# A change to a kernel

A Trainium2 kernel in raw Bass. Each change is traced through the code before it is run; then its result is given, and at the end why.

## The inputs

From the reference program:

~~~python
kernel_name = 'mk_lm_tower_d1_tok_ids2048_r4_478724'
~~~

The reference program's inputs, by name, type and shape:

~~~text
x: int32 [32, 512]
L0_tok_emb_table: float32 [50257, 128]
L0_tok_conv_w: float32 [128, 128, 3]
L0_tok_conv_b: float32 [128]
L0_tok_spos0: float32 [128, 128]
L0_tok_spos1: float32 [128, 128]
L0_attn_w_qkv: float32 [1536, 512]
L0_attn_b_qkv: float32 [1536]
L0_attn_w_out: float32 [512, 512]
L0_attn_b_out: float32 [512]
L0_ffn_weight: float32 [512, 512]
L0_ffn_bias: float32 [512]
~~~

## The kernel

This version passes the check below. Parts that the changes do not touch are left out, as marked.

~~~python
from contextlib import ExitStack
import concourse.bass as bass
from concourse import mybir
ALU = mybir.AluOpType
ACT = mybir.ActivationFunctionType
F32 = mybir.dt.float32
F16 = mybir.dt.float16
I32 = mybir.dt.int32
AX_X = mybir.AxisListType.X
P = 128
T = 512
NT = T // P
PAD = 2
# ... lines 14 to 19 stand in the diff
LN1_STEPS = 10
LN2_STEPS = 4
def lm_tower(nc, ids, emb, pos, conv_w, conv_b, spos0, spos1, w_qkv, b_qkv, w_out_t, b_out, w_ffn_t, b_ffn, out):
    B = out.shape[0]
    ctx = ExitStack()
    with ctx:
        def sb(name, shape, dt=F32):
            return ctx.enter_context(nc.sbuf_tensor(name, shape, dt))
        def sem(name):
            return ctx.enter_context(nc.semaphore(name))
        ids_sb = sb("ids_sb", [P, B * NT], I32)
        ident = sb("ident", [P, P])
        ones = sb("ones", [P, P])
        pos_sb = sb("pos_sb", [P, NT, P])
# ... lines 34 to 39 stand in the diff
        w_ffn_sb = sb("w_ffn_sb", [P, NT, T])
        b_out_sb = sb("b_out_sb", [P, T])
        b_ffn_sb = sb("b_ffn_sb", [P, T])
        b_wide = sb("b_wide", [P, 2, NT, P])
        m_hi = sb("m_hi", [P, NT, T], F16)
        m_lo = sb("m_lo", [P, NT, T], F16)
# ... lines 46 to 52 stand in the diff
        attn_bias = sb("attn_bias", [P, T])
        wsum = sb("wsum", [P, 1])
        wscale = sb("wscale", [P, 3])
# ... lines 56 to 58 left out
        ch_max = sb("ch_max", [P, 2, NT])
        ch_sum = sb("ch_sum", [P, 2, NT])
        ch_rcp = sb("ch_rcp", [P, 2, NT])
# ... lines 62 to 69 stand in the diff
        rstd1 = sb("rstd1", [P, 4, NT])
        n = sb("n", [P, NT, T])
        junk = sb("junk", [P, T])
        row_term = sb("row_term", [P, NT])
        nt_hi = sb("nt_hi", [P, NT, T], F16)
        nt_lo = sb("nt_lo", [P, NT, T], F16)
        q_hi = sb("q_hi", [P, NT, T], F16)
        q_lo = sb("q_lo", [P, NT, T], F16)
        v_hi = sb("v_hi", [P, NT, T], F16)
        v_lo = sb("v_lo", [P, NT, T], F16)
# ... lines 80 to 85 left out
        pt_hi = sb("pt_hi", [P, NT, NT, P], F16)
        pt_lo = sb("pt_lo", [P, NT, NT, P], F16)
# ... lines 88 to 90 left out
        mv2 = sb("mv2", [P, NT, 2])
        rstd2 = sb("rstd2", [P, 4, NT])
        n2 = sb("n2", [P, NT, T])
# ... lines 94 to 99 stand in the diff
        tp = [ctx.enter_context(nc.psum_tensor(f"tp{k}", [P, T], F32)) for k in range(2)]
        fr = [ctx.enter_context(nc.psum_tensor(f"fr{k}", [P, T], F32)) for k in range(2)]
        ids_loaded = sem("ids_loaded")
        tower_loaded = sem("tower_loaded")
        attn_loaded = sem("attn_loaded")
        out_loaded = sem("out_loaded")
        ffn_loaded = sem("ffn_loaded")
        ident_zeroed = sem("ident_zeroed")
# ... lines 108 to 113 stand in the diff
        bias_mm_ready = sem("bias_mm_ready")
        bias_ready = sem("bias_ready")
        abs_ready = sem("abs_ready")
        abs_total = sem("abs_total")
        tern_step = sem("tern_step")
        tern_ready = sem("tern_ready")
        idx_ready = sem("idx_ready")
        rows_gathered = sem("rows_gathered")
        xe_ready = sem("xe_ready")
        x_t_ready = sem("x_t_ready")
        h_x_ready = sem("h_x_ready")
# ... lines 125 to 131 stand in the diff
        ext_ready = sem("ext_ready")
        h_ext_ready = sem("h_ext_ready")
        ln1_step = sem("ln1_step")
        ln1_root = sem("ln1_root")
        n_scale_ready = sem("n_scale_ready")
        n_ready = sem("n_ready")
        row_term_ready = sem("row_term_ready")
        h_attn_ready = sem("h_attn_ready")
        nt_ready, nt_high, nt_split = sem("nt_ready"), sem("nt_high"), sem("nt_split")
# ... lines 141 to 158 left out
        def half(j):
            return slice(j * P, (j + 1) * P)
        block = ctx.enter_context(nc.Block())
        @block.sync
        def _(sp):
            sp.sem_inc(y_stored, 64)
            sp.dma_start(ids_sb[:, :], ids).then_inc(ids_loaded, 16)
            sp.dma_start(pos_sb[:, :, :], pos).then_inc(tower_loaded, 16)
            sp.dma_start(conv_w_sb[:, :, :], conv_w).then_inc(tower_loaded, 16)
# ... lines 168 to 178 stand in the diff
            sp.dma_start(b_out_sb[:, :], b_out.partition_broadcast(P)).then_inc(out_loaded, 16)
            sp.dma_start(w_ffn_sb[:, :, :], w_ffn_t.rearrange("(c p) t -> p c t", p=P)).then_inc(ffn_loaded, 16)
            sp.dma_start(b_ffn_sb[:, :], b_ffn.partition_broadcast(P)).then_inc(ffn_loaded, 16)
            with sp.Fori(0, B) as b:
                for j in range(NT):
                    sp.wait_ge(y_ready, 4 * b + (j + 5))
                    sp.dma_start(out[b, half(j), :], y[:, j, :]).then_inc(y_stored, 16)
            sp.wait_ge(y_stored, 64 * (B + 1))
# ... lines 187 to 193 stand in the diff
            nc.gpsimd.affine_select(out=ident[:, :], in_=ident[:, :], compare_op=ALU.not_equal, fill=1.0,
                                    base=0, pattern=[[-1, P]], channel_multiplier=1).then_inc(consts_ready, 1)
            pool.wait_ge(ids_loaded, 16)
            def take_ids(b):
                nc.gpsimd.tensor_copy(idx[:, :], ids_sb[:, bass.ts(b, NT)]).then_inc(idx_ready, 1)
            def gather():
                for c in range(NT):
                    nc.gpsimd.indirect_dma_start(
                        out=gathered_sb[:, c, :], out_offset=None, in_=emb,
# ... lines 203 to 209 stand in the diff
                for j in range(NT):
                    pool.wait_ge(h1_ready, 4 * b + (j + 1))
                    nc.gpsimd.tensor_tensor(out=h1_ffn[:, j, :], in0=h1[:, j, :], in1=b_ffn_sb[:, :],
                                            op=ALU.add).then_inc(h1_ffn_ready, 1)
# ... lines 214 to 217 left out
            pool.wait_ge(rows_gathered, 64)
# ... lines 219 to 221 left out
            pool.wait_ge(bias_ready, 4)
            pool.wait_ge(ffn_loaded, 32)
            def batch(b, more):
                pool.wait_ge(n_ready, 4 * b + 4)
# ... lines 226 to 240 left out
        def _(pe):
            def transpose4(dst, src, done):
                for c in range(NT):
                    last = nc.tensor.transpose(dst[:, half(c)], src(c), ident[:, :])
                last.then_inc(done, 1)
            def split_product(dst, a_hi, a_lo, b_hi, b_lo, done):
                for c in range(NT):
                    nc.tensor.matmul(dst[:, :], a_hi(c), b_hi(c), start=(c == 0), stop=False)
                    nc.tensor.matmul(dst[:, :], a_hi(c), b_lo(c), start=False, stop=False)
                    last = nc.tensor.matmul(dst[:, :], a_lo(c), b_hi(c), start=False, stop=(c == NT - 1))
# ... lines 251 to 280 stand in the diff
                transpose4(fr[bank], lambda c: n[:, c, half(j)], nt_ready)
            def queries(b, j, bank):
                pe.wait_ge(nt_split, 4 * b + 4)
                split_product(mm[bank], lambda c: m_hi[:, c, half(j)], lambda c: m_lo[:, c, half(j)],
                              lambda c: nt_hi[:, c, :], lambda c: nt_lo[:, c, :], q_ready)
            def values(b, j):
                if j >= 2:
                    pe.wait_ge(y_ready, 4 * b + 4)
                split_product(mm[j], lambda c: nt_hi[:, c, half(j)], lambda c: nt_lo[:, c, half(j)],
                              lambda c: vo_hi[:, c, :], lambda c: vo_lo[:, c, :], v_ready)
            def scores(b, j):
                pe.wait_ge(v_split, 4 * b + (j + 1))
                pe.wait_ge(q_split, 4 * b + 4)
                split_product(mm[j], lambda c: q_hi[:, c, half(j)], lambda c: q_lo[:, c, half(j)],
                              lambda c: nt_hi[:, c, :], lambda c: nt_lo[:, c, :], scores_ready)
            def prob_transpose(b, j, bank):
                pe.wait_ge(prob_ready, 4 * b + (j + 1))
                transpose4(tp[bank], lambda c: prob[:, j, half(c)], pt_ready)
            def attend(b, j):
                pe.wait_ge(pt_split, 4 * b + (j + 1))
                split_product(mm[j], lambda c: pt_hi[:, j, c, :], lambda c: pt_lo[:, j, c, :],
                              lambda c: v_hi[:, c, :], lambda c: v_lo[:, c, :], o_ready)
            def n2_transpose(b, j, bank):
                pe.wait_ge(n2_ready, 4 * b + (j + 1))
                transpose4(tp[bank], lambda c: n2[:, j, half(c)], n2t_ready)
            def ffn(b, j, bank):
                pe.wait_ge(n2t_split, 4 * b + (j + 1))
                for c in range(NT):
                    nc.tensor.matmul(mm[bank][:, :], n2t_hi[:, j, c, :], tern[:, c, :],
                                     start=(c == 0), stop=False)
# ... lines 311 to 332 stand in the diff
                    nc.tensor.matmul(tp[0][:, j:j + 1], w_qkv_sb[:, NT + c, half(j)], b_qkv_sb[:, c:c + 1],
                                     start=(c == 0), stop=(c == NT - 1))
            for c in range(NT):
# ... lines 336 to 371 stand in the diff
                values(b, 0)
                if tower:
                    x_transpose(f)
                    sel_transpose(f, 0)
                values(b, 1)
                if tower:
                    convolution(f)
                values(b, 2)
                if tower:
                    extension(f, 0)
                    conv_transpose(f)
                values(b, 3)
                scores(b, 0)
                if tower:
                    sel_transpose(f, 1)
                scores(b, 1)
                if tower:
                    extension(f, 1)
# ... lines 390 to 397 left out
                if tower:
                    pe.wait_ge(h_ext_ready, 2 * f + 2)
                    nt_transpose(f, 0, 0)
                    nt_transpose(f, 1, 1)
                attend(b, 2)
                if tower:
                    pe.wait_ge(nt_split, 4 * f + 2)
                    nt_transpose(f, 2, 0)
                    nt_transpose(f, 3, 1)
# ... lines 407 to 417 left out
                if tower:
# ... lines 419 to 421 left out
                if tower:
                    pe.wait_ge(q_split, 4 * f + 1)
                ffn(b, 1, 0)
                if tower:
# ... lines 426 to 430 left out
                if tower:
# ... lines 432 to 434 left out
                if tower:
# ... lines 436 to 440 left out
        def _(act):
            def high(dst, src, ready, ready_at, done, bias=None):
                act.wait_ge(ready, ready_at)
                if bias is None:
                    nc.scalar.activation(dst, src, ACT.Copy).then_inc(done, 1)
                else:
                    nc.scalar.activation(dst, src, ACT.Identity, bias=bias).then_inc(done, 1)
            def channel_exp(f, w):
                act.wait_ge(softpos_step, SOFTPOS_STEPS * (2 * f + w) + 2)
# ... lines 450 to 468 stand in the diff
                act.wait_ge(done, done_at)
                nc.scalar.activation(out_rs, out_ln, ACT.Exp, scale=-0.5).then_inc(done, 1)
            def ln1_guess(f):
                rsqrt_guess(rstd1[:, 0, :], rstd1[:, 1, :], mv1[:, :, 1], ln1_step, LN1_STEPS * f + 8,
# ... lines 473 to 476 left out
            def nt_half(f, j, bank):
                high(nt_hi[:, j, :], fr[bank][:, :], nt_ready, 4 * f + (j + 1), nt_high)
            def query_half(b, j, bank):
                high(q_hi[:, j, :], mm[bank][:, :], q_ready, 4 * b + (j + 1), q_high, bias=q_bias[:, j:j + 1])
            def value_half(b, j):
                high(v_hi[:, j, :], mm[j][:, :], v_ready, 4 * b + (j + 1), v_high)
            def score_exp(b, j):
                act.wait_ge(shift_step, 3 * (4 * b + j) + 3)
                nc.scalar.activation(prob[:, j, :], mm[j][:, :], ACT.Exp, bias=s_bias[:, j:j + 1], scale=SCALE,
                                     accum_out=p_sum[:, j:j + 1]).then_inc(prob_ready, 1)
            def prob_half(b, j, bank):
                high(pt_hi[:, j, :, :].rearrange("p c k -> p (c k)"), tp[bank][:, :],
                     pt_ready, 4 * b + (j + 1), pt_high)
            def n2_half(b, j, bank):
                high(n2t_hi[:, j, :, :].rearrange("p c k -> p (c k)"), tp[bank][:, :],
# ... lines 492 to 513 stand in the diff
            channel_exp(1, 0)
            def batch(b, tower, embed_next):
                f = b + 1
# ... lines 517 to 523 stand in the diff
                value_half(b, 2)
                if tower:
                    store_ext(f, 0)
                    channel_exp(f, 1)
# ... lines 528 to 534 stand in the diff
                    ln1_guess(f)
                score_exp(b, 2)
# ... lines 537 to 542 left out
                if tower:
                    nt_half(f, 0, 0)
                    nt_half(f, 1, 1)
                ln2_guess(b, 1)
                if tower:
                    nt_half(f, 2, 0)
                    nt_half(f, 3, 1)
                ln2_guess(b, 2)
                ln2_guess(b, 3)
                if tower:
                    query_half(f, 0, 0)
                n2_half(b, 0, 0)
                if tower:
                    query_half(f, 1, 1)
                n2_half(b, 1, 1)
                if tower:
                    query_half(f, 2, 3)
                n2_half(b, 2, 0)
                if tower:
# ... lines 562 to 570 left out
        def _(dve):
            def low(dst, src, hi, high_done, at, done, bias=None):
                dve.wait_ge(high_done, at)
                if bias is None:
                    nc.vector.tensor_tensor(out=dst, in0=src, in1=hi, op=ALU.subtract).then_inc(done, 1)
                else:
                    nc.vector.scalar_tensor_tensor(out=dst, in0=src, scalar=bias, in1=hi, op0=ALU.add,
                                                   op1=ALU.subtract).then_inc(done, 1)
# ... lines 579 to 585 stand in the diff
                at = SOFTPOS_STEPS * (2 * f + w)
                if w == 0:
                    dve.wait_ge(xe_ready, f + 1)
                    src = xe[:, :, :]
                else:
                    dve.wait_ge(conv_t_ready, f + 1)
                    src = fr[1][:, :].rearrange("p (c k) -> p c k", c=NT)
                nc.vector.reduce_max(ch_max[:, w, :], src, AX_X).then_inc(softpos_step, 1)
                dve.wait_ge(softpos_step, at + 1)
                nc.vector.tensor_tensor(out=shifted[:, :, :], in0=src,
                                        in1=ch_max[:, w, :].unsqueeze(2).to_broadcast([P, NT, P]),
                                        op=ALU.subtract).then_inc(softpos_step, 1)
            def channel_softmax(f, w):
                at = SOFTPOS_STEPS * (2 * f + w)
                dve.wait_ge(ch_exp_ready, 2 * f + (w + 1))
                nc.vector.reduce_sum(ch_sum[:, w, :], ch_exp[:, :, :], AX_X).then_inc(softpos_step, 1)
                dve.wait_ge(softpos_step, at + 3)
                nc.vector.reciprocal(ch_rcp[:, w, :], ch_sum[:, w, :]).then_inc(softpos_step, 1)
                dve.wait_ge(softpos_step, at + 4)
# ... lines 605 to 612 stand in the diff
                for j in range(NT):
                    nc.vector.bn_aggr(mv1[:, j, :], stats1[:, j, :]).then_inc(ln1_step, 1)
            def refine(r, var, root, root_at, step, at):
                dve.wait_ge(root, root_at)
                nc.vector.scalar_tensor_tensor(out=r[2], in0=var, scalar=LN_EPS, in1=r[1], op0=ALU.add,
                                               op1=ALU.mult).then_inc(step, 1)
                dve.wait_ge(step, at + 1)
                nc.vector.scalar_tensor_tensor(out=r[2], in0=r[2], scalar=-0.5, in1=r[1], op0=ALU.mult,
                                               op1=ALU.mult).then_inc(step, 1)
                dve.wait_ge(step, at + 2)
                return nc.vector.scalar_tensor_tensor(out=r[3], in0=r[2], scalar=1.5, in1=r[1], op0=ALU.add,
                                                      op1=ALU.mult)
            def ln1_scale(f):
                at = LN1_STEPS * f
                dve.wait_ge(ln1_step, at + 8)
                refine([rstd1[:, k, :] for k in range(4)], mv1[:, :, 1], ln1_root, 2 * f + 2, ln1_step, at + 8
                       ).then_inc(n_scale_ready, 1)
# ... lines 630 to 642 stand in the diff
            def nt_rest(f, j, bank):
                low(nt_lo[:, j, :], fr[bank][:, :], nt_hi[:, j, :], nt_high, 4 * f + (j + 1), nt_split)
            def query_rest(b, j, bank):
                low(q_lo[:, j, :], mm[bank][:, :], q_hi[:, j, :], q_high, 4 * b + (j + 1), q_split,
                    bias=q_bias[:, j:j + 1])
            def value_rest(b, j):
                low(v_lo[:, j, :], mm[j][:, :], v_hi[:, j, :], v_high, 4 * b + (j + 1), v_split)
            def score_shift(b, j):
                at = 3 * (4 * b + j)
                dve.wait_ge(scores_ready, 4 * b + (j + 1))
                if j == 0:
                    dve.wait_ge(row_term_ready, 4 * b + 4)
                nc.vector.reduce_max(s_max[:, j:j + 1], mm[j][:, :], AX_X).then_inc(shift_step, 1)
                dve.wait_ge(shift_step, at + 1)
                nc.vector.tensor_tensor(out=s_top[:, j:j + 1], in0=s_max[:, j:j + 1], in1=row_term[:, j:j + 1],
                                        op=ALU.add).then_inc(shift_step, 1)
                dve.wait_ge(shift_step, at + 2)
                nc.vector.tensor_scalar(s_bias[:, j:j + 1], row_term[:, j:j + 1], s_top[:, j:j + 1], SCALE,
                                        ALU.subtract, ALU.mult).then_inc(shift_step, 1)
            def prob_rest(b, j, bank):
                low(pt_lo[:, j, :, :].rearrange("p c k -> p (c k)"), tp[bank][:, :],
                    pt_hi[:, j, :, :].rearrange("p c k -> p (c k)"), pt_high, 4 * b + (j + 1), pt_split)
            def add_attention(b, j):
                if j == 0:
                    dve.wait_ge(h_attn_ready, 4 * b + 4)
# ... lines 668 to 671 left out
                nc.vector.scalar_tensor_tensor(out=h1[:, j, :], in0=mm[j][:, :], scalar=p_rcp[:, j:j + 1],
                                               in1=h_attn[:, j, :], op0=ALU.mult, op1=ALU.add
                                               ).then_inc(h1_ready, 1)
            def ln2_stats(b, j):
                at = LN2_STEPS * (4 * b + j)
                dve.wait_ge(h1_ready, 4 * b + (j + 1))
                nc.vector.bn_stats(stats2[:, j, :], h1[:, j, :]).then_inc(ln2_step, 1)
                dve.wait_ge(ln2_step, at + 1)
                nc.vector.memset(spare[:, :], 0.0)
                nc.vector.bn_aggr(mv2[:, j, :], stats2[:, j, :]).then_inc(ln2_step, 1)
            def ln2_normalise(b, j):
                at = LN2_STEPS * (4 * b + j)
                dve.wait_ge(ln2_step, at + 2)
                refine([rstd2[:, k, j:j + 1] for k in range(4)], mv2[:, j, 1:2],
                       ln2_root, 2 * (4 * b + j) + 2, ln2_step, at + 2).then_inc(n2_scale_ready, 1)
                dve.wait_ge(n2_scale_ready, 4 * b + (j + 1))
                nc.vector.tensor_scalar(n2[:, j, :], h1[:, j, :], mv2[:, j, 0:1], rstd2[:, 3, j:j + 1],
                                        ALU.subtract, ALU.mult).then_inc(n2_ready, 1)
            def n2_rest(b, j, bank):
                low(n2t_lo[:, j, :, :].rearrange("p c k -> p (c k)"), tp[bank][:, :],
                    n2t_hi[:, j, :, :].rearrange("p c k -> p (c k)"), n2t_high, 4 * b + (j + 1), n2t_split)
            def add_ffn(b, j, bank):
# ... lines 694 to 696 left out
                dve.wait_ge(f_ready, 4 * b + (j + 1))
                nc.vector.scalar_tensor_tensor(out=y[:, j, :], in0=mm[bank][:, :], scalar=wscale[:, 0:1],
# ... lines 699 to 745 stand in the diff
                                    ).then_inc(tern_step, 1)
            dve.wait_ge(tern_step, 2)
            nc.vector.tensor_scalar(wscale[:, 2:3], wscale[:, 1:2], -1.0, None, ALU.mult).then_inc(tern_step, 1)
# ... lines 749 to 778 stand in the diff
                if tower:
# ... lines 780 to 785 stand in the diff
                    ln1_stats(CEXT_BLK)
                    ln1_finish_stats(f)
# ... lines 788 to 814 stand in the diff
                ln2_stats(b, 3)
                if tower:
                    query_rest(f, 0, 0)
                n2_rest(b, 0, 0)
                ln2_normalise(b, 3)
                if tower:
                    query_rest(f, 1, 1)
                n2_rest(b, 1, 1)
                add_ffn(b, 0, 2)
                if embed_next:
                    embed(f + 1)
                    channel_shift(f + 1, 0)
                if tower:
                    query_rest(f, 2, 3)
# ... lines 829 to 835 stand in the diff
                if embed_next:
                    channel_softmax(f + 1, 0)
# ... lines 838 to 851 left out
def kernel(x, L0_tok_emb_table, L0_tok_conv_w, L0_tok_conv_b, L0_tok_spos0, L0_tok_spos1, L0_attn_w_qkv,
# ... lines 853 to 857 left out
    cols = [
# ... lines 859 to 866 left out
        ("b_qkv", np.asarray(L0_attn_b_qkv).reshape(3 * NT, P).T),
# ... lines 868 to 882 left out
~~~

## The check

Each version is built for the chip and then run in the instruction-level simulator with its race detector on. The run must end, and the outputs must be finite and agree with the reference within bounds. A version can fail by a data race, a semaphore race, a deadlock, NaN or inf, wrong values, a read of memory that it has not written, or a refusal by the build. The simulator fills memory that was never written with NaN and refuses most reads of bytes that still belong to an earlier tile.

## Change 1, to the kernel above

~~~diff
--- before.py
+++ after.py
@@ -14,6 +14,8 @@
 TAPS = 3
 LN_EPS = 1e-5
 W_EPS = 1e-10
+W_UP = 64.0
+SEL_UP = 1024.0
 SCALE = float(T) ** -0.5
 X_BLK, XEXT_BLK, CONV_BLK, CEXT_BLK = range(4)
 SOFTPOS_STEPS = 5
@@ -34,6 +36,10 @@
         conv_w_sb = sb("conv_w_sb", [P, TAPS, P])
         conv_b_sb = sb("conv_b_sb", [P, 1])
         spos_sb = sb("spos_sb", [P, 2, P])
+        conv_w_hi = sb("conv_w_hi", [P, TAPS, P], F16)
+        conv_w_lo = sb("conv_w_lo", [P, TAPS, P], F16)
+        spos_hi = sb("spos_hi", [P, 2, P], F16)
+        spos_lo = sb("spos_lo", [P, 2, P], F16)
         w_qkv_sb = sb("w_qkv_sb", [P, 3 * NT, T])
         b_qkv_sb = sb("b_qkv_sb", [P, 3 * NT])
         w_out_sb = sb("w_out_sb", [P, NT, T])
@@ -46,7 +52,6 @@
         vo_hi = sb("vo_hi", [P, NT, T], F16)
         vo_lo = sb("vo_lo", [P, NT, T], F16)
         tern = sb("tern", [P, NT, T], F16)
-        below = sb("below", [P, NT, T])
         q_bias = sb("q_bias", [P, NT])
         key_row = sb("key_row", [P, T])
         bqbk = sb("bqbk", [P, 1])
@@ -62,8 +67,11 @@
         shifted = sb("shifted", [P, NT, P])
         ch_exp = sb("ch_exp", [P, NT, P])
         sel = sb("sel", [P, NT, P])
-        sel_t = sb("sel_t", [P, T])
-        h = sb("h", [P, NT, PAD + T])
+        x_hi = sb("x_hi", [P, PAD + T], F16)
+        x_lo = sb("x_lo", [P, PAD + T], F16)
+        sel_hi = sb("sel_hi", [P, T], F16)
+        sel_lo = sb("sel_lo", [P, T], F16)
+        h = sb("h", [P, NT, T])
         h_attn = sb("h_attn", [P, NT, T])
         stats1 = sb("stats1", [P, NT, 6])
         mv1 = sb("mv1", [P, NT, 2])
@@ -94,6 +102,7 @@
         n2t_hi = sb("n2t_hi", [P, NT, NT, P], F16)
         n2t_lo = sb("n2t_lo", [P, NT, NT, P], F16)
         y = sb("y", [P, NT, T])
+        below = y
         ln_eps = sb("ln_eps", [P, 1])
         spare = sb("spare", [P, 1])
         mm = [ctx.enter_context(nc.psum_tensor(f"mm{k}", [P, T], F32)) for k in range(4)]
@@ -108,6 +117,8 @@
         consts_ready = sem("consts_ready")
         pads_zeroed = sem("pads_zeroed")
         wide_ready = sem("wide_ready")
+        small_high = sem("small_high")
+        small_split = sem("small_split")
         merged_ready = sem("merged_ready")
         merged_hi = sem("merged_hi")
         merged_split = sem("merged_split")
@@ -125,7 +136,9 @@
         softpos_step = sem("softpos_step")
         ch_exp_ready = sem("ch_exp_ready")
         sel_t_ready = sem("sel_t_ready")
-        sel_t_copied = sem("sel_t_copied")
+        sel_high = sem("sel_high")
+        sel_split = sem("sel_split")
+        x_split = sem("x_split")
         conv_ready = sem("conv_ready")
         h_conv_ready = sem("h_conv_ready")
         conv_t_ready = sem("conv_t_ready")
@@ -168,11 +181,12 @@
             sp.dma_start(conv_b_sb[:, :], conv_b).then_inc(tower_loaded, 16)
             sp.dma_start(spos_sb[:, 0, :], spos0).then_inc(tower_loaded, 16)
             sp.dma_start(spos_sb[:, 1, :], spos1).then_inc(tower_loaded, 16)
+            sp.dma_start(b_qkv_sb[:, :], b_qkv).then_inc(tower_loaded, 16)
             for part in range(2):
                 sp.dma_start(w_qkv_sb[:, part * NT:(part + 1) * NT, :],
                              w_qkv[part * T:(part + 1) * T, :].rearrange("(c p) t -> p c t", p=P)
                              ).then_inc(attn_loaded, 16)
-            sp.dma_start(b_qkv_sb[:, :], b_qkv).then_inc(attn_loaded, 16)
+            sp.wait_ge(rows_gathered, 64)
             sp.dma_start(w_qkv_sb[:, 2 * NT:, :],
                          w_qkv[2 * T:, :].rearrange("(c p) t -> p c t", p=P)).then_inc(out_loaded, 16)
             sp.dma_start(w_out_sb[:, :, :], w_out_t.rearrange("(c p) t -> p c t", p=P)).then_inc(out_loaded, 16)
@@ -187,7 +201,8 @@
         @block.gpsimd
         def _(pool):
             nc.gpsimd.memset(ident[:, :], 0.0).then_inc(ident_zeroed, 1)
-            nc.gpsimd.memset(h[:, :, 0:PAD], 0.0).then_inc(pads_zeroed, 1)
+            nc.gpsimd.memset(x_hi[:, 0:PAD], 0.0).then_inc(pads_zeroed, 1)
+            nc.gpsimd.memset(x_lo[:, 0:PAD], 0.0).then_inc(pads_zeroed, 1)
             nc.gpsimd.memset(ones[:, :], 1.0).then_inc(consts_ready, 1)
             nc.gpsimd.memset(ln_eps[:, :], LN_EPS).then_inc(consts_ready, 1)
             pool.wait_ge(ident_zeroed, 1)
@@ -203,7 +218,7 @@
                         in_offset=bass.IndirectOffsetOnAxis(ap=idx[:, c:c + 1], axis=0)
                     ).then_inc(rows_gathered, 16)
             def add_attention_bias(j):
-                nc.gpsimd.tensor_tensor(out=h_attn[:, j, :], in0=h[:, j, PAD:], in1=attn_bias[:, :],
+                nc.gpsimd.tensor_tensor(out=h_attn[:, j, :], in0=h[:, j, :], in1=attn_bias[:, :],
                                         op=ALU.add).then_inc(h_attn_ready, 1)
             def add_ffn_bias(b):
                 pool.wait_ge(y_ready, 4 * b + 4)
@@ -251,30 +266,30 @@
                 last.then_inc(done, 1)
             def x_transpose(f):
                 pe.wait_ge(xe_ready, f + 1)
-                pe.wait_ge(h_ext_ready, 2 * f)
                 transpose4(fr[0], lambda c: xe[:, c, :], x_t_ready)
             def sel_transpose(f, w):
                 pe.wait_ge(softpos_step, SOFTPOS_STEPS * (2 * f + (w + 1)))
-                if w == 0:
-                    pe.wait_ge(sel_t_copied, 2 * f)
                 transpose4(fr[1], lambda c: sel[:, c, :], sel_t_ready)
             def convolution(f):
-                pe.wait_ge(h_x_ready, f + 1)
+                pe.wait_ge(x_split, f + 1)
                 for k in range(TAPS):
-                    last = nc.tensor.matmul(fr[0][:, :], conv_w_sb[:, k, :], h[:, X_BLK, k:k + T],
-                                            start=(k == 0), stop=(k == TAPS - 1))
+                    nc.tensor.matmul(fr[0][:, :], conv_w_hi[:, k, :], x_hi[:, k:k + T], start=(k == 0), stop=False)
+                    nc.tensor.matmul(fr[0][:, :], conv_w_hi[:, k, :], x_lo[:, k:k + T], start=False, stop=False)
+                    last = nc.tensor.matmul(fr[0][:, :], conv_w_lo[:, k, :], x_hi[:, k:k + T],
+                                            start=False, stop=(k == TAPS - 1))
                 last.then_inc(conv_ready, 1)
             def conv_transpose(f):
                 pe.wait_ge(h_conv_ready, f + 1)
-                pe.wait_ge(sel_t_copied, 2 * f + 1)
-                transpose4(fr[1], lambda c: h[:, CONV_BLK, PAD + c * P:PAD + (c + 1) * P], conv_t_ready)
+                transpose4(fr[1], lambda c: h[:, CONV_BLK, half(c)], conv_t_ready)
             def extension(f, w):
-                pe.wait_ge(sel_t_copied, 2 * f + (w + 1))
+                pe.wait_ge(sel_split, 2 * f + (w + 1))
                 if w == 0:
                     pe.wait_ge(h_conv_ready, f + 1)
                 else:
                     pe.wait_ge(h_ext_ready, 2 * f + 1)
-                nc.tensor.matmul(fr[0][:, :], spos_sb[:, w, :], sel_t[:, :], start=True, stop=True
+                nc.tensor.matmul(fr[0][:, :], spos_hi[:, w, :], sel_hi[:, :], start=True, stop=False)
+                nc.tensor.matmul(fr[0][:, :], spos_hi[:, w, :], sel_lo[:, :], start=False, stop=False)
+                nc.tensor.matmul(fr[0][:, :], spos_lo[:, w, :], sel_hi[:, :], start=False, stop=True
                                  ).then_inc(ext_ready, 1)
             def nt_transpose(f, j, bank):
                 pe.wait_ge(n_ready, 4 * f + 4)
@@ -311,22 +326,31 @@
                     last = nc.tensor.matmul(mm[bank][:, :], n2t_lo[:, j, c, :], tern[:, c, :],
                                             start=False, stop=(c == NT - 1))
                 last.then_inc(f_ready, 1)
-            pe.wait_ge(consts_ready, 3)
-            pe.wait_ge(pads_zeroed, 1)
-            x_transpose(0)
-            pe.wait_ge(tower_loaded, 80)
-            sel_transpose(0, 0)
-            convolution(0)
-            extension(0, 0)
-            conv_transpose(0)
-            sel_transpose(0, 1)
-            extension(0, 1)
-            pe.wait_ge(attn_loaded, 48)
-            for j in range(NT):
+            def key_query_merge(j):
                 for c in range(NT):
                     last = nc.tensor.matmul(mm[j][:, :], w_qkv_sb[:, c, half(j)], w_qkv_sb[:, NT + c, :],
                                             start=(c == 0), stop=(c == NT - 1))
                 last.then_inc(merged_ready, 1)
+            def value_out_merge(j):
+                pe.wait_ge(merged_split, j + 1)
+                for c in range(NT):
+                    last = nc.tensor.matmul(mm[j][:, :], w_qkv_sb[:, 2 * NT + c, half(j)], w_out_sb[:, c, :],
+                                            start=(c == 0), stop=(c == NT - 1))
+                last.then_inc(merged_ready, 1)
+            pe.wait_ge(attn_loaded, 32)
+            key_query_merge(0)
+            pe.wait_ge(consts_ready, 3)
+            pe.wait_ge(pads_zeroed, 2)
+            x_transpose(0)
+            sel_transpose(0, 0)
+            key_query_merge(1)
+            pe.wait_ge(small_split, 2)
+            convolution(0)
+            key_query_merge(2)
+            extension(0, 0)
+            conv_transpose(0)
+            key_query_merge(3)
+            sel_transpose(0, 1)
             pe.wait_ge(wide_ready, 8)
             for j in range(NT):
                 for c in range(NT):
@@ -336,36 +360,34 @@
                 last = nc.tensor.matmul(tp[0][:, NT:NT + 1], b_wide[:, 0, c, :], b_qkv_sb[:, c:c + 1],
                                         start=(c == 0), stop=(c == NT - 1))
             last.then_inc(bias_mm_ready, 1)
+            extension(0, 1)
             for c in range(NT):
                 last = nc.tensor.matmul(tp[1][:, :], b_wide[:, 0, c, :], w_qkv_sb[:, c, :],
                                         start=(c == 0), stop=(c == NT - 1))
             last.then_inc(bias_mm_ready, 1)
             pe.wait_ge(out_loaded, 48)
-            for j in range(NT):
-                pe.wait_ge(merged_split, j + 1)
-                for c in range(NT):
-                    last = nc.tensor.matmul(mm[j][:, :], w_qkv_sb[:, 2 * NT + c, half(j)], w_out_sb[:, c, :],
-                                            start=(c == 0), stop=(c == NT - 1))
-                last.then_inc(merged_ready, 1)
+            value_out_merge(0)
+            value_out_merge(1)
             pe.wait_ge(h_ext_ready, 2)
+            nt_transpose(0, 0, 0)
+            nt_transpose(0, 1, 1)
+            value_out_merge(2)
+            pe.wait_ge(nt_split, 2)
+            nt_transpose(0, 2, 0)
+            nt_transpose(0, 3, 1)
+            value_out_merge(3)
+            pe.wait_ge(bias_ready, 3)
             for c in range(NT):
-                last = nc.tensor.matmul(fr[0][:, :], b_wide[:, 1, c, :], w_out_sb[:, c, :],
+                last = nc.tensor.matmul(tp[0][:, :], b_wide[:, 1, c, :], w_out_sb[:, c, :],
                                         start=(c == 0), stop=(c == NT - 1))
             last.then_inc(bias_mm_ready, 1)
             pe.wait_ge(abs_ready, 1)
-            pe.wait_ge(sel_t_copied, 2)
-            nc.tensor.matmul(fr[1][:, 0:1], ones[:, :], wsum[:, :], start=True, stop=True).then_inc(abs_total, 1)
-            pe.wait_ge(bias_ready, 4)
-            nt_transpose(0, 0, 0)
-            pe.wait_ge(tern_step, 1)
-            nt_transpose(0, 1, 1)
-            pe.wait_ge(nt_split, 2)
-            nt_transpose(0, 2, 0)
-            nt_transpose(0, 3, 1)
+            nc.tensor.matmul(tp[1][:, 0:1], ones[:, :], wsum[:, :], start=True, stop=True).then_inc(abs_total, 1)
             for j in range(NT):
                 pe.wait_ge(merged_split, NT + j + 1)
                 queries(0, j, j)
             pe.wait_ge(tern_ready, 1)
+            pe.wait_ge(bias_ready, 4)
             pe.wait_ge(q_split, 4)
             def batch(b, tower):
                 f = b + 1
@@ -450,19 +472,22 @@
                 nc.scalar.activation(ch_exp[:, :, :], shifted[:, :, :], ACT.Exp).then_inc(ch_exp_ready, 1)
             def store_x(f):
                 act.wait_ge(x_t_ready, f + 1)
-                act.wait_ge(h_attn_ready, 4 * f)
-                nc.scalar.activation(h[:, X_BLK, PAD:], fr[0][:, :], ACT.Copy).then_inc(h_x_ready, 1)
-            def store_sel(f, w):
+                nc.scalar.activation(x_hi[:, PAD:], fr[0][:, :], ACT.Copy)
+                if not isinstance(f, int):
+                    act.wait_ge(h_attn_ready, 4 * f)
+                nc.scalar.activation(h[:, X_BLK, :], fr[0][:, :], ACT.Copy).then_inc(h_x_ready, 1)
+            def sel_half(f, w):
                 act.wait_ge(sel_t_ready, 2 * f + (w + 1))
-                nc.scalar.activation(sel_t[:, :], fr[1][:, :], ACT.Copy).then_inc(sel_t_copied, 1)
+                nc.scalar.activation(sel_hi[:, :], fr[1][:, :], ACT.Copy, scale=SEL_UP).then_inc(sel_high, 1)
             def store_conv(f):
                 act.wait_ge(conv_ready, f + 1)
-                nc.scalar.activation(h[:, CONV_BLK, PAD:], fr[0][:, :], ACT.Identity, bias=conv_b_sb[:, :]
-                                     ).then_inc(h_conv_ready, 1)
+                nc.scalar.activation(h[:, CONV_BLK, :], fr[0][:, :], ACT.Identity, bias=conv_b_sb[:, :],
+                                     scale=1.0 / W_UP).then_inc(h_conv_ready, 1)
             def store_ext(f, w):
                 act.wait_ge(ext_ready, 2 * f + (w + 1))
                 blk = XEXT_BLK if w == 0 else CEXT_BLK
-                nc.scalar.activation(h[:, blk, PAD:], fr[0][:, :], ACT.Copy).then_inc(h_ext_ready, 1)
+                nc.scalar.activation(h[:, blk, :], fr[0][:, :], ACT.Copy, scale=1.0 / (W_UP * SEL_UP)
+                                     ).then_inc(h_ext_ready, 1)
             def rsqrt_guess(out_ln, out_rs, var, ready, ready_at, done, done_at):
                 act.wait_ge(ready, ready_at)
                 nc.scalar.activation(out_ln, var, ACT.Ln, bias=ln_eps[:, :]).then_inc(done, 1)
@@ -492,22 +517,33 @@
                      n2t_ready, 4 * b + (j + 1), n2t_high)
             act.wait_ge(consts_ready, 3)
             nc.scalar.preload_act_table_set("natural_log_exp_and_others")
+            act.wait_ge(tower_loaded, 96)
+            nc.scalar.activation(conv_w_hi[:, :, :], conv_w_sb[:, :, :], ACT.Copy, scale=W_UP
+                                 ).then_inc(small_high, 1)
+            nc.scalar.activation(spos_hi[:, :, :], spos_sb[:, :, :], ACT.Copy, scale=W_UP).then_inc(small_high, 1)
+            def merged_half(dst, j, at):
+                high(dst[:, j, :], mm[j][:, :], merged_ready, at + j + 1, merged_hi)
             channel_exp(0, 0)
+            merged_half(m_hi, 0, 0)
             store_x(0)
-            act.wait_ge(tower_loaded, 80)
-            store_sel(0, 0)
+            sel_half(0, 0)
+            merged_half(m_hi, 1, 0)
             store_conv(0)
+            merged_half(m_hi, 2, 0)
             store_ext(0, 0)
             channel_exp(0, 1)
-            store_sel(0, 1)
+            merged_half(m_hi, 3, 0)
+            sel_half(0, 1)
             store_ext(0, 1)
             ln1_guess(0)
-            for j in range(NT):
-                high(m_hi[:, j, :], mm[j][:, :], merged_ready, j + 1, merged_hi)
-            for j in range(NT):
-                high(vo_hi[:, j, :], mm[j][:, :], merged_ready, NT + j + 1, merged_hi)
-            for j, bank in enumerate((0, 1, 0, 1)):
-                nt_half(0, j, bank)
+            merged_half(vo_hi, 0, NT)
+            merged_half(vo_hi, 1, NT)
+            nt_half(0, 0, 0)
+            nt_half(0, 1, 1)
+            merged_half(vo_hi, 2, NT)
+            nt_half(0, 2, 0)
+            nt_half(0, 3, 1)
+            merged_half(vo_hi, 3, NT)
             act.wait_ge(bias_ready, 2)
             for j in range(NT):
                 query_half(0, j, j)
@@ -517,7 +553,7 @@
                 value_half(b, 0)
                 if tower:
                     store_x(f)
-                    store_sel(f, 0)
+                    sel_half(f, 0)
                 value_half(b, 1)
                 if tower:
                     store_conv(f)
@@ -528,7 +564,7 @@
                 value_half(b, 3)
                 score_exp(b, 0)
                 if tower:
-                    store_sel(f, 1)
+                    sel_half(f, 1)
                 score_exp(b, 1)
                 if tower:
                     store_ext(f, 1)
@@ -579,7 +615,7 @@
             def embed(f):
                 dve.wait_ge(rows_gathered, 64 * (f + 1))
                 if isinstance(f, int):
-                    dve.wait_ge(tower_loaded, 80)
+                    dve.wait_ge(tower_loaded, 96)
                 nc.vector.scalar_tensor_tensor(out=xe[:, :, :], in0=gathered_sb[:, :, :], scalar=float(P) ** 0.5,
                                                in1=pos_sb[:, :, :], op0=ALU.mult, op1=ALU.add).then_inc(xe_ready, 1)
             def channel_shift(f, w):
@@ -605,8 +641,14 @@
                 nc.vector.tensor_tensor(out=sel[:, :, :], in0=ch_exp[:, :, :],
                                         in1=ch_rcp[:, w, :].unsqueeze(2).to_broadcast([P, NT, P]),
                                         op=ALU.mult).then_inc(softpos_step, 1)
+            def x_rest(f):
+                low(x_lo[:, PAD:], fr[0][:, :], x_hi[:, PAD:], h_x_ready, f + 1, x_split)
+            def sel_rest(f, w):
+                dve.wait_ge(sel_high, 2 * f + (w + 1))
+                nc.vector.scalar_tensor_tensor(out=sel_lo[:, :], in0=fr[1][:, :], scalar=SEL_UP, in1=sel_hi[:, :],
+                                               op0=ALU.mult, op1=ALU.subtract).then_inc(sel_split, 1)
             def ln1_stats(blk):
-                nc.vector.bn_stats(stats1[:, blk, :], h[:, blk, PAD:]).then_inc(ln1_step, 1)
+                nc.vector.bn_stats(stats1[:, blk, :], h[:, blk, :]).then_inc(ln1_step, 1)
             def ln1_finish_stats(f):
                 dve.wait_ge(ln1_step, LN1_STEPS * f + 4)
                 nc.vector.memset(spare[:, :], 0.0)
@@ -630,13 +672,14 @@
             def ln1_normalise(f, blocks):
                 dve.wait_ge(n_scale_ready, f + 1)
                 for j in blocks:
-                    nc.vector.tensor_scalar(n[:, j, :], h[:, j, PAD:], mv1[:, j, 0:1], rstd1[:, 3, j:j + 1],
+                    nc.vector.tensor_scalar(n[:, j, :], h[:, j, :], mv1[:, j, 0:1], rstd1[:, 3, j:j + 1],
                                             ALU.subtract, ALU.mult).then_inc(n_ready, 1)
-            def query_row_terms(f):
-                for j in range(NT):
-                    dve.wait_ge(n_ready, 4 * f + (j + 1))
-                    if j:
-                        dve.wait_ge(row_term_ready, 4 * f + j)
+            def query_row_terms(b, tiles):
+                for j in tiles:
+                    if j == 0:
+                        dve.wait_ge(n_ready, 4 * b + 4)
+                    else:
+                        dve.wait_ge(row_term_ready, 4 * b + j)
                     nc.vector.tensor_tensor_reduce(out=junk[:, :], in0=n[:, j, :], in1=key_row[:, :], scale=1.0,
                                                    scalar=bqbk[:, :], op0=ALU.mult, op1=ALU.add,
                                                    accum_out=row_term[:, j:j + 1]).then_inc(row_term_ready, 1)
@@ -699,47 +742,66 @@
                                                in1=h1_ffn[:, j, :], op0=ALU.mult, op1=ALU.add
                                                ).then_inc(y_ready, 1)
             dve.sem_inc(y_ready, NT)
+            def merged_rest(dst, dst_hi, j, at):
+                low(dst[:, j, :], mm[j][:, :], dst_hi[:, j, :], merged_hi, at + j + 1, merged_split)
+            dve.wait_ge(consts_ready, 3)
+            dve.wait_ge(tower_loaded, 96)
+            for part in range(2):
+                for c in range(NT):
+                    col = (1 + part) * NT + c
+                    nc.vector.tensor_scalar(b_wide[:, part, c, :], ones[:, :], b_qkv_sb[:, col:col + 1], None,
+                                            ALU.mult).then_inc(wide_ready, 1)
+            dve.wait_ge(small_high, 2)
+            nc.vector.scalar_tensor_tensor(out=conv_w_lo[:, :, :], in0=conv_w_sb[:, :, :], scalar=W_UP,
+                                           in1=conv_w_hi[:, :, :], op0=ALU.mult, op1=ALU.subtract
+                                           ).then_inc(small_split, 1)
+            nc.vector.scalar_tensor_tensor(out=spos_lo[:, :, :], in0=spos_sb[:, :, :], scalar=W_UP,
+                                           in1=spos_hi[:, :, :], op0=ALU.mult, op1=ALU.subtract
+                                           ).then_inc(small_split, 1)
             embed(0)
             channel_shift(0, 0)
             channel_softmax(0, 0)
-            dve.wait_ge(h_x_ready, 1)
+            merged_rest(m_lo, m_hi, 0, 0)
+            x_rest(0)
+            sel_rest(0, 0)
             ln1_stats(X_BLK)
+            merged_rest(m_lo, m_hi, 1, 0)
             dve.wait_ge(h_conv_ready, 1)
             ln1_stats(CONV_BLK)
+            merged_rest(m_lo, m_hi, 2, 0)
+            channel_shift(0, 1)
             dve.wait_ge(h_ext_ready, 1)
             ln1_stats(XEXT_BLK)
-            channel_shift(0, 1)
             channel_softmax(0, 1)
+            merged_rest(m_lo, m_hi, 3, 0)
+            sel_rest(0, 1)
+            dve.wait_ge(bias_mm_ready, 1)
+            nc.vector.tensor_copy(q_bias[:, :], tp[0][:, 0:NT]).then_inc(bias_ready, 1)
+            nc.vector.tensor_copy(bqbk[:, :], tp[0][:, NT:NT + 1]).then_inc(bias_ready, 1)
             dve.wait_ge(h_ext_ready, 2)
             ln1_stats(CEXT_BLK)
             ln1_finish_stats(0)
             ln1_scale(0)
             ln1_normalise(0, range(NT))
-            dve.wait_ge(consts_ready, 3)
-            dve.wait_ge(attn_loaded, 48)
-            for part in range(2):
-                for c in range(NT):
-                    col = (1 + part) * NT + c
-                    nc.vector.tensor_scalar(b_wide[:, part, c, :], ones[:, :], b_qkv_sb[:, col:col + 1], None,
-                                            ALU.mult).then_inc(wide_ready, 1)
-            for j in range(NT):
-                low(m_lo[:, j, :], mm[j][:, :], m_hi[:, j, :], merged_hi, j + 1, merged_split)
-            dve.wait_ge(bias_mm_ready, 1)
-            nc.vector.tensor_copy(q_bias[:, :], tp[0][:, 0:NT]).then_inc(bias_ready, 1)
-            nc.vector.tensor_copy(bqbk[:, :], tp[0][:, NT:NT + 1]).then_inc(bias_ready, 1)
             dve.wait_ge(bias_mm_ready, 2)
             nc.vector.tensor_copy(key_row[:, :], tp[1][:, :]).then_inc(bias_ready, 1)
-            for j in range(NT):
-                low(vo_lo[:, j, :], mm[j][:, :], vo_hi[:, j, :], merged_hi, NT + j + 1, merged_split)
-            dve.wait_ge(bias_mm_ready, 3)
-            dve.wait_ge(out_loaded, 48)
-            nc.vector.tensor_tensor(out=attn_bias[:, :], in0=fr[0][:, :], in1=b_out_sb[:, :],
-                                    op=ALU.add).then_inc(bias_ready, 1)
+            merged_rest(vo_lo, vo_hi, 0, NT)
             dve.wait_ge(ffn_loaded, 32)
             nc.vector.tensor_reduce(wsum[:, :], w_ffn_sb[:, :, :].rearrange("p c t -> p (c t)"), AX_X, ALU.add,
                                     apply_absolute_value=True).then_inc(abs_ready, 1)
+            merged_rest(vo_lo, vo_hi, 1, NT)
+            nt_rest(0, 0, 0)
+            nt_rest(0, 1, 1)
+            merged_rest(vo_lo, vo_hi, 2, NT)
+            nt_rest(0, 2, 0)
+            nt_rest(0, 3, 1)
+            merged_rest(vo_lo, vo_hi, 3, NT)
+            dve.wait_ge(bias_mm_ready, 3)
+            dve.wait_ge(out_loaded, 48)
+            nc.vector.tensor_tensor(out=attn_bias[:, :], in0=tp[0][:, :], in1=b_out_sb[:, :],
+                                    op=ALU.add).then_inc(bias_ready, 1)
             dve.wait_ge(abs_total, 1)
-            nc.vector.tensor_scalar(wscale[:, 0:1], fr[1][:, 0:1], 1.0 / (T * T), None, ALU.mult
+            nc.vector.tensor_scalar(wscale[:, 0:1], tp[1][:, 0:1], 1.0 / (T * T), None, ALU.mult
                                     ).then_inc(tern_step, 1)
             dve.wait_ge(tern_step, 1)
             nc.vector.tensor_scalar(wscale[:, 1:2], wscale[:, 0:1], W_EPS, 0.5, ALU.add, ALU.mult
@@ -749,30 +811,32 @@
             dve.wait_ge(tern_step, 3)
             nc.vector.tensor_scalar(below[:, :, :], w_ffn_sb[:, :, :], wscale[:, 2:3], None, ALU.is_lt
                                     ).then_inc(tern_step, 1)
+            dve.wait_ge(bias_ready, 4)
+            query_rest(0, 0, 0)
             dve.wait_ge(tern_step, 4)
             nc.vector.scalar_tensor_tensor(out=tern[:, :, :], in0=w_ffn_sb[:, :, :], scalar=wscale[:, 1:2],
                                            in1=below[:, :, :], op0=ALU.is_gt, op1=ALU.subtract
                                            ).then_inc(tern_ready, 1)
-            for j, bank in enumerate((0, 1, 0, 1)):
-                nt_rest(0, j, bank)
-            dve.wait_ge(bias_ready, 4)
-            for j in range(NT):
-                query_rest(0, j, j)
-            query_row_terms(0)
+            query_rest(0, 1, 1)
+            query_rest(0, 2, 2)
             embed(1)
             channel_shift(1, 0)
+            query_rest(0, 3, 3)
             channel_softmax(1, 0)
             def batch(b, tower, embed_next):
                 f = b + 1
                 value_rest(b, 0)
+                if tower:
+                    x_rest(f)
+                    sel_rest(f, 0)
+                query_row_terms(b, (0, 1))
                 value_rest(b, 1)
-                if tower:
-                    dve.wait_ge(h_x_ready, f + 1)
+                query_row_terms(b, (2, 3))
+                if tower:
                     ln1_stats(X_BLK)
                 value_rest(b, 2)
                 if tower:
                     channel_shift(f, 1)
-                    dve.wait_ge(h_conv_ready, f + 1)
                     ln1_stats(CONV_BLK)
                     channel_softmax(f, 1)
                 value_rest(b, 3)
@@ -780,6 +844,8 @@
                     dve.wait_ge(h_ext_ready, 2 * f + 1)
                     ln1_stats(XEXT_BLK)
                 score_shift(b, 0)
+                if tower:
+                    sel_rest(f, 1)
                 score_shift(b, 1)
                 if tower:
                     dve.wait_ge(h_ext_ready, 2 * f + 2)
@@ -788,27 +854,29 @@
                 score_shift(b, 2)
                 if tower:
                     ln1_scale(f)
-                    ln1_normalise(f, (0, 1))
+                    ln1_normalise(f, (0,))
                 prob_rest(b, 0, 0)
                 score_shift(b, 3)
                 if tower:
-                    ln1_normalise(f, (2, 3))
+                    ln1_normalise(f, (1, 2))
                 prob_rest(b, 1, 1)
+                if tower:
+                    ln1_normalise(f, (3,))
                 add_attention(b, 0)
                 ln2_stats(b, 0)
                 prob_rest(b, 2, 0)
                 ln2_normalise(b, 0)
                 add_attention(b, 1)
-                ln2_stats(b, 1)
                 prob_rest(b, 3, 1)
                 if tower:
                     nt_rest(f, 0, 0)
                     nt_rest(f, 1, 1)
-                ln2_normalise(b, 1)
+                ln2_stats(b, 1)
                 add_attention(b, 2)
                 if tower:
                     nt_rest(f, 2, 0)
                     nt_rest(f, 3, 1)
+                ln2_normalise(b, 1)
                 ln2_stats(b, 2)
                 add_attention(b, 3)
                 ln2_normalise(b, 2)
@@ -829,7 +897,6 @@
                 n2_rest(b, 2, 0)
                 add_ffn(b, 1, 0)
                 if tower:
-                    query_row_terms(f)
                     query_rest(f, 3, 1)
                 n2_rest(b, 3, 1)
                 add_ffn(b, 2, 2)
~~~

### Trace

1. The hunks, in order.
   - Constants `W_UP`, `SEL_UP`.
   - New fp16 buffers `conv_w_hi/lo`, `spos_hi/lo`, `x_hi/lo`, `sel_hi/lo`. `sel_t` goes, `h` loses its pad, and `below` becomes an alias of `y`.
   - Semaphores `small_high`, `small_split`, `sel_high`, `sel_split`, `x_split` replace `sel_t_copied`.
   - SP: `b_qkv` moves to `tower_loaded`, and a wait on `rows_gathered` is added.
   - Pool: pads are zeroed in `x_hi`/`x_lo`, and `h` is indexed without a pad.
   - PE: three waits leave the transposes, conv and extension become three-product splits, and the prologue is interleaved. The bias and abs totals move from `fr` to `tp`.
   - ACT: `store_x` writes `x_hi` then `h`, and its `h_attn_ready` wait is now conditional. `sel_half` and descaling are added, and the prologue is reordered.
   - DVE: `x_rest`, `sel_rest`, `query_row_terms(b, tiles)`, a new prologue, and moved batch calls.

2. DMA counts. `tower_loaded` receives pos, conv_w, conv_b, spos0, spos1, b_qkv: 6 × 16 = 96, matching all `96` waits. `attn_loaded` gets two parts, 32. `out_loaded` gets w_qkv part 2, w_out, b_out: 48. PE reads `b_qkv_sb` after `wide_ready` 8, which DVE raises after `tower_loaded` 96. SP's `rows_gathered` 64 comes from the first gather, which needs `ids_sb`, loaded earlier by SP. No cycle closes there.

3. Space. Per partition, `below` frees 8192 bytes, `sel_t` 2048 and the `h` pads 32. Additions are 1536 + 1024 + 2056 + 2048 = 6664 bytes. The total shrinks.

4. Scaling. Weights carry 64, sel carries 1024. `sel` is at most 1, so `sel_hi` is at most 1024, inside fp16. Conv is descaled by `1.0 / W_UP` before the bias, since the Trainium skill's ScalarE page gives func(scale * in + bias). Extension is descaled by 1/65536. `x_lo` equals fr[0] minus `x_hi`. Values hold.

5. Does `x_hi` lack an increment? `activation(x_hi[:, PAD:] ...)` carries none, but the next ACT instruction raises `h_x_ready`. The Trainium skill (PSUM page) calls the ScalarE queue strict FIFO, so that later completion is taken to cover it. Overwriting `x_hi` follows `x_t_ready`, whose transposes come after convolution(f-1) on PE. Pads: `pads_zeroed` 2 is waited for by PE. Closed.

6. Bank fr[0]. x_transpose(f) lost `h_ext_ready`; the last readers are `nt_half`/`nt_rest` of tile 2, and `queries` waits for `nt_split` 4b+4 earlier on PE. Convolution waits for `x_split`, which follows both ACT reads and the DVE read. Extension 0 waits for `h_conv_ready`, extension 1 for `h_ext_ready` 2f+1. Ordered.

7. Bank fr[1]. sel_transpose(f,0) follows the same `nt_split` wait. conv_transpose follows extension(f,0), whose `sel_split` 2f+1 covers `sel_half` and `sel_rest`. sel_transpose(f,1) waits for softpos_step 5(2f+2), after DVE's shift read. nt_transpose follows extension(f,1), `sel_split` 2f+2. `sel_hi` is rewritten only after the later transpose completes, behind the extension that read it.

8. Prologue by hand.
   - PE merges 0, transposes x and sel 0, and merges 1.
   - ACT runs channel_exp(0,0), m_hi 0, store_x, sel_half, m_hi 1.
   - DVE runs m_lo 0, x_rest, sel_rest, m_lo 1. `x_split` 1 frees the convolution.
   - `h_conv_ready` 1 then `sel_split` 1 free extension 0 and conv_transpose. DVE's channel_shift(0,1) gets `conv_t_ready` 1.
   - Merge 3 gives `merged_hi` 4, and sel_transpose(0,1) needs softpos 10, raised before m_lo 3.
   - vo 0 and 1 reach `merged_split` 6; nt 0 and 1 raise `nt_split` 2; then vo 2, nt 2 and 3, vo 3 reach 8.
   - tp[0] is rewritten after `bias_ready` 3, as is tp[1].
   - query_rest(0,0) needs q_high 1 from queries(0,0), issued before PE waits for `tern_ready`. No cycle.

9. `below = y`. It is written at tern_step 4 and read by the `tern` instruction. add_ffn(0,0) writes `y` after `f_ready`, whose ffn reads `tern` after `tern_ready` 1. SP reads `y` only at `y_ready` 5, after `dve.sem_inc(y_ready, NT)` and add_ffn. Closed.

10. DVE batch. The dropped `h_conv_ready` wait is covered by channel_shift's `conv_t_ready`, whose transpose waits for h_conv_ready. Row terms are taken from `n` before ln1_normalise(f) overwrites it, and score_shift waits for 4b+4. For LN2, stats 1, normalise 1, stats 2 keep ln2_step at 4, 6, 8, 10 of each batch. ACT's guess(1) precedes nt_half(f,2), and DVE's stats(1) precedes nt_rest(f,2). No cycle.

11. The conditional wait: is it a no-op only for f = 0? The new lines are `if not isinstance(f, int):` and `act.wait_ge(h_attn_ready, 4 * f)`. For f = 0 the wait is trivial. But `batch(b, tower, embed_next)` takes Python flags, tested with `if tower:`. The prologue already does embed(1), and batch b embeds b+2, so embed_next must be false at b = B-2 while tower is true, and tower false at B-1. Those two batches need calls of their own outside a runtime loop. The calls stand in left-out lines (562 to 570); a call batch(B-2, True, False) has f = B-1 as a plain int. In that form the wait vanishes for a nonzero f.

12. Does anything else order it? With B = 4, say, b = 2 and f = 3. Pool waits for n_ready 12, then reads `in0=h[:, j, :]` for batch 2, raising h_attn_ready to 12. ACT's store_x(3) writes `h[:, X_BLK, :]` after value_half(2,0) and x_t_ready 4.
   - x_transpose(3) needs xe_ready 4, hence the gather of row 3. Its embed runs in DVE's batch 1, so Pool issues it by then, before Pool's batch-2 adds can be needed.
   - values(2,0) needs `nt`, `vo` and previous splits, none from those adds.
   - DVE's wait for h_attn_ready 12 is in add_attention(2,0), later than x_rest(3).
   - PE's y_ready 12 concerns batch 1's outputs and sits in values(2,2).

   So Pool's read and ACT's write of `h` have no ordering edge. store_conv and store_ext have no such wait either; they leaned on store_x's. The old line was unconditional.

13. In time, n_ready 12 arrives midway through the previous batch, so the adds likely finish first and values may stay right. That does not order the accesses; a race detector judges the missing edge.

14. Weighing. Counts, banks, scaling, space and prologue progress close. The one open fault is the dropped `h_attn_ready` wait for the last tower batch, on `h` between Pool and ACT. It depends on the tail being called with a plain integer, which the flags imply but the unseen call would settle. A data race is forecast, with a pass as the alternative.

Verdict before the run: it fails with a data race (chance of passing: 37 in 100).

### Result

The version failed with a data race.

~~~text
RaceCondition: Single-core race (core 0)
WRITE(h) without proper synchronization with prior op READ(h) which is Pool instruction #442, but this WRITE is only synchronized with Pool instructions through #439.
Prior Instruction I-211 :  PL TensorTensor wait:S[n_ready]>=124 out=[dt.float32@h_attn_set:[[2048, 128], [1, 512]]] in=[dt.float32@h_set:[[2048, 128], [1, 512]], dt.float32@attn_bias_set:[[512, 128], [1, 512]]] op=AluOpType.add  update:S[h_attn_ready]++1
Current Instruction I-1326 : ACT Activation out=[dt.float32@h_set:[[2048, 128], [1, 512]]] in=[dt.float32@fr0_set:[[512, 128], [1, 512]], 0, 1, 0] func=ActivationFunctionType.Copy  update:S[h_x_ready]++1
~~~

## Trying a fix

Steps 11 and 12 found this: `n_ready` 124 is 4b+4 for b = 30, so Pool's add reads `h` while `store_x(31)`, which raises `h_x_ready`, writes it. A plain-int 31 skips the wait. Waiting unconditionally for `h_attn_ready` 4 * 31 = 124 supplies the edge.

~~~diff
--- before.py
+++ after.py
@@ -474,6 +474,5 @@
                 act.wait_ge(x_t_ready, f + 1)
                 nc.scalar.activation(x_hi[:, PAD:], fr[0][:, :], ACT.Copy)
-                if not isinstance(f, int):
-                    act.wait_ge(h_attn_ready, 4 * f)
+                act.wait_ge(h_attn_ready, 4 * f)
                 nc.scalar.activation(h[:, X_BLK, :], fr[0][:, :], ACT.Copy).then_inc(h_x_ready, 1)
             def sel_half(f, w):
~~~

The count 124 covers all four Pool adds of batch 30, and `store_conv` and `store_ext` follow on ACT behind the same wait. At f = 0 the target is 0, as in the passing kernel. Those adds need only `n_ready` 124, raised in DVE's batch 29, and earlier Pool work, so no cycle is expected. The loop form already held this wait. The remaining risk is another race in the last batches that this one hid. Chance of passing: 90 in 100.

The patched version passed the check.

The run confirms that the unconditional wait removes the reported race and that no other fault shows in the simulator; the patched version was not run on a chip. The patch cures the fault. It gives up only the skipped wait at f = 0, whose target is 0, and still lets the `x_hi` write go ahead of the wait. The plain-integer call and the order of Pool's batch stand in left-out lines, so the first is inferred from the message and the second is assumed.

## Why change 1 failed

The rule that decides the case is in the Trainium skill's overview: engines run independently, and unsynchronised access to the same memory is a real hazard. Before the change, the unconditional `act.wait_ge(h_attn_ready, 4 * f)` protected these lines for every kind of index.

A chip is exposed too. A late Pool add would read row 31's data. Since the adds become ready a batch earlier, corruption may be rare; not run.

The trace in hindsight. Steps 11 and 12 decided it, and they hold. Their example used B = 4, with 3 as the last tower index; the message shows the same formula at a larger batch count.

Step 11 rested on left-out calls, inferred from the flags; the result bears out that the last tower index came as a plain integer. Step 13's timing remains a likelihood, since no run shows when the adds finish. The patched version passes with every other change kept, which agrees with the counts and bank orders of steps 2 and 5 to 10 in the simulator, though no run tested those hunks alone.

To carry over. When a wait is made conditional on the index being a Python integer, check every integer call, including the last iterations peeled off a runtime loop, and not just the first, where the wait was trivial. For each such call, look for another chain that orders the overwrite after the other engine's read.
